# A change to a kernel

A Trainium2 kernel in raw Bass. Each change is traced through the code before it is run; then its result is given, and at the end why.

## The inputs

From the reference program:

~~~python
kernel_name = 'mk_seq_preln_d1_jaxref_r8_4eab13'
_drawn_inputs = setup_inputs
def setup_inputs(seed: int=0):
    np.random.seed(seed)
    _w = jnp.asarray
    def _L0_attn_setup():
        import jax, jax.numpy as jnp
        import numpy as np
        EMBED_DIM = 128
        BLOCK_SIZE = 256
        key = jax.random.key(seed)
        kx, kk, kq, kv = jax.random.split(key, 4)
        s = 1.0 / np.sqrt(EMBED_DIM)
        x = jax.random.normal(kx, (4, BLOCK_SIZE, EMBED_DIM), dtype=jnp.float32)
        Wk = jax.random.uniform(kk, (EMBED_DIM, EMBED_DIM), jnp.float32, -s, s)
        Wq = jax.random.uniform(kq, (EMBED_DIM, EMBED_DIM), jnp.float32, -s, s)
        Wv = jax.random.uniform(kv, (EMBED_DIM, EMBED_DIM), jnp.float32, -s, s)
        return {'x': x, 'Wk': Wk, 'Wq': Wq, 'Wv': Wv}
    _L0_attn_in = _L0_attn_setup()
    def _L0_ffn_setup():
        import jax, jax.numpy as jnp
        import numpy as np
        B, S, DIM = (2, 256, 128)
        HID = 256
        E, NSH, TOPK = (8, 2, 2)
        def _ffn(x, w1, w2, w3):
            return jax.nn.silu(x @ w1.T) * (x @ w3.T) @ w2.T
        key = jax.random.key(seed)
        ks = jax.random.split(key, 8)
        sc = 0.02
        return {'x': jax.random.normal(ks[0], (B, S, DIM), jnp.float32), 'router_w': jax.random.normal(ks[1], (E, DIM), jnp.float32) * sc, 'expert_bias': jnp.zeros((E,), jnp.float32), 'w1': jax.random.normal(ks[2], (E, HID, DIM), jnp.float32) * sc, 'w3': jax.random.normal(ks[3], (E, HID, DIM), jnp.float32) * sc, 'w2': jax.random.normal(ks[4], (E, DIM, HID), jnp.float32) * sc, 'sw1': jax.random.normal(ks[5], (NSH, HID, DIM), jnp.float32) * sc, 'sw3': jax.random.normal(ks[6], (NSH, HID, DIM), jnp.float32) * sc, 'sw2': jax.random.normal(ks[7], (NSH, DIM, HID), jnp.float32) * sc}
    _L0_ffn_in = _L0_ffn_setup()
    _d = {'L0_attn_x': _L0_attn_in['x'], 'L0_attn_Wk': _L0_attn_in['Wk'], 'L0_attn_Wq': _L0_attn_in['Wq'], 'L0_attn_Wv': _L0_attn_in['Wv'], 'L0_ffn_router_w': _L0_ffn_in['router_w'], 'L0_ffn_expert_bias': _L0_ffn_in['expert_bias'], 'L0_ffn_w1': _L0_ffn_in['w1'], 'L0_ffn_w3': _L0_ffn_in['w3'], 'L0_ffn_w2': _L0_ffn_in['w2'], 'L0_ffn_sw1': _L0_ffn_in['sw1'], 'L0_ffn_sw3': _L0_ffn_in['sw3'], 'L0_ffn_sw2': _L0_ffn_in['sw2']}
    _x0 = _d['L0_attn_x']
    _d['L0_attn_x'] = jax.random.normal(jax.random.fold_in(jax.random.key(seed), 1), (4, 1024, 128), dtype=_x0.dtype)
    del _x0
    return _d
def setup_inputs(seed=0):
    import zlib
    import numpy as np
    out = dict(_drawn_inputs(seed))
    spreads = {'L0_ffn_expert_bias': (0.0, 0.8)}
    factors = {'L0_ffn_router_w': 8.0,
     'L0_ffn_w1': 8.0,
     'L0_ffn_w3': 8.0,
     'L0_ffn_w2': 8.0,
     'L0_ffn_sw1': 4.847,
     'L0_ffn_sw3': 4.826,
     'L0_ffn_sw2': 4.836}
    for name, (base, spread) in spreads.items():
        noise = np.random.default_rng([zlib.crc32(name.encode()), seed]).standard_normal(out[name].shape)
        drawn = base * np.exp(spread * noise) if base else spread * noise
        out[name] = jnp.asarray(drawn.astype(out[name].dtype))
    for name, factor in factors.items():
        out[name] = (out[name] * factor).astype(out[name].dtype)
    return out
~~~

## The kernel

This version passes the check below. Parts that the changes do not touch are left out, as marked.

~~~python
from contextlib import ExitStack
import concourse.bass as bass
from concourse import mybir
F32 = mybir.dt.float32
F32R = mybir.dt.float32r
BF16 = mybir.dt.bfloat16
I32 = mybir.dt.int32
U32 = mybir.dt.uint32
ALU = mybir.AluOpType
ACT = mybir.ActivationFunctionType
AXX = mybir.AxisListType.X
P = 128
CREDIT = 3
EPS = 1e-5
MASKED = -3.0e38
def done(n):
    return n + 1 + CREDIT
class Own:
    def __init__(self, eng, sem):
        self.eng, self.sem, self.n = eng, sem, 0
    def inc(self, ins):
        self.n += 1
        ins.then_inc(self.sem, 1)
    def wait(self):
        self.eng.wait_ge(self.sem, self.n)
    def link(self, ins):
        self.inc(ins)
        self.wait()
def build(nc, x, small, wall, out, xbuf, ybuf, HID, E):
    B, T, C = x.shape
    NX = wall.shape[1]
    NSH = NX - E
    NTOK = B * T
    NT = NTOK // P
    TB = T // P
    NA = B * TB
    KTOP = 2
    REGION = NTOK + P
    ROW = C + 2
    SLOTS = 4 * -(-((KTOP * NTOK + E * (P - 1)) // P) // 4)
    PAIRS = SLOTS // 2
    SPARE = SLOTS - KTOP * NTOK // P
    GT = 4
    NG = NT // GT
    NB = 4
    WCOLS = 2 * HID + HID // P * C
    DOWN = 2 * HID
    VW = C + 4
    SCALE = float(C) ** -0.5
# ... lines 50 to 53 left out
    with ExitStack() as ctx:
        def sb(name, shape, dt=F32):
            return ctx.enter_context(nc.sbuf_tensor(name, shape, dt))
        def sem(name):
            return ctx.enter_context(nc.semaphore(name))
        x_all = sb("x_all", [P, NT, C])
        w_parts = sb("w_parts", [P, NX, 4, 2, P], F32R)
        w_dn = sb("w_dn", [P, NX, 2 * C])
        RAWS = 3
# ... lines 63 to 106 left out
        sil = [sb(f"sil{n}", [P, 512]) for n in range(2)]
        hs = [[a[:, h * 512:h * 512 + 512] for a in (prob, pT)[n] for h in range(2)] for n in range(2)]
        x2h = [sb(f"x2h{n}", [P, 512], F32R) for n in range(2)]
        x2l = [sb(f"x2l{n}", [P, 512], F32R) for n in range(2)]
# ... lines 111 to 130 left out
        ehid = [sb(f"ehid{n}", [P, 512]) for n in range(2)]
        ehT = [sb(f"ehT{n}", [P, 512]) for n in range(2)]
        yrow = [sb(f"yrow{n}", [P, 2, C]) for n in range(2)]
        yid = [sb(f"yid{n}", [P, 2], I32) for n in range(2)]
# ... lines 135 to 137 left out
        ps = ctx.enter_context(nc.psum_tensor("ps", [P, 8 * 512], F32))
        def bank(n, cols=512, first=0):
            return ps[:, n * 512 + first:n * 512 + first + cols]
        ORDER = [n // 2 if n % 2 == 0 else TB - 1 - n // 2 for n in range(TB)]
        TILES = [sorted(ORDER[0:GT]), sorted(ORDER[GT:TB])]
        def chunks(k):
            i = ORDER[k]
            return [(0, i + 1)] if k % 2 == 0 else [(0, 4), (4, i + 1)]
        CH = [sum(len(chunks(m)) for m in range(k)) for k in range(TB)]
        NCH = CH[-1] + len(chunks(TB - 1))
        def chunk_no(n, h):
            return NCH * (n // TB) + CH[n % TB] + h
        def chunk_bank(c):
            return (1, 4)[c % 2]
        def pick(a, g):
            a = a.rearrange("p (u v) w -> p u v w", v=2)
            return a[:, 0:4:3, :, :] if g % 2 == 0 else a[:, 1:3, :, :]
        def fours(a):
            return a.rearrange("p (u v w) -> p u v w", u=2, v=2)
        def unit_banks(n):
            return (2, 3) if n % 2 == 0 else (0, 1)
        def down_bank(g):
            return 4 if g % 2 == 0 else 6
        def halves(a, k):
            return a.rearrange("p (s h) -> p s h", s=2)[:, :, k * HID:(k + 1) * HID]
        def slots(a):
            return a.rearrange("p (s h) -> p s h", s=2)
        def pair_banks(par):
            return ps[:, (2 + 2 * par) * 512:(4 + 2 * par) * 512]
        def rstd_of(b):
            return rstd1[:, b, :] if b < 2 else rstd2[:, 2 * (b - 2), GT:GT + TB]
        def pow_cols(g):
            return GT + TB if g % 2 == 0 and g // 2 + 2 < B else GT
        def part(n, m, s):
            return w_parts[:, n, m, s, :]
        def alone(eng):
            eng.sem_inc(S["passed"], 1)
        s_x0 = [sem(f"s_xhead{n}") for n in range(2)]
        s_x = [sem(f"s_xin{n}") for n in range(B)]
        s_small = sem("s_small")
        s_w = sem("s_wall")
        s_raw = [sem(f"s_raw{n}") for n in range(RAWS)]
        s_pad0 = sem("s_pad0")
# ... lines 181 to 186 left out
        S = {n: sem("s_" + n) for n in (
            "pool own passed ident const whi wlo x2hi x2lo xlo "
            "mm mt st1 pow1 norm1d shift1 norm1 fill fo score nmax prob pT pTout pv x2 "
            "st2 pow2 norm2 t2 t2o row1 lg rt1 gap tanh rk rt2 "
            "gu silu mul dn addb "
            "padpos tabr tab tx xhi emeta eh esilu emul eth ehT ey eyout yid ysent yall fin").split()}
        def after(eng, name, n):
            if n >= 0:
                eng.wait_ge(S[name], n + 1)
        block = ctx.enter_context(nc.Block())
        def credit(eng, *which):
            for n in which:
                eng.sem_inc(S[n], CREDIT)
        @block.sync
        def _(sp):
# ... lines 202 to 207 left out
            for n in range(NX):
                after(sp, "wlo", n - RAWS)
                sp.dma_start(raw[n % RAWS][:].rearrange("p m c -> p (m c)"), wall[:, n, 0:DOWN]).then_inc(s_raw[n % RAWS], 16)
                if n == RAWS - 1:
                    sp.dma_start(w_dn[:], wall[:, :, DOWN:WCOLS]).then_inc(s_w, 16)
            sp.wait_ge(S["const"], 1)
            for n in range(8):
# ... lines 215 to 228 left out
            def load_slots(i, off):
                p, par = 2 * i + off, off % 2
                sp.wait_ge(S["tx"], done(p - 2))
                sp.wait_ge(S["emeta"], done(p - 2))
                for k in range(2):
                    r = sp.value_load(slot_ri[0:1, bass.ds(2 * p + k, 1)], min_val=0, max_val=E * REGION + 7 * P)
                    q = 2 * par + k
                    sp.dma_start(xg[:, q, :], xbuf[bass.ds(r, P), :]).then_inc(s_xg[q], 16)
# ... lines 237 to 250 left out
        def _(pl):
# ... lines 252 to 279 left out
            def row_names(b):
                for k in range(KTOP):
                    own.inc(pl.iota(xrow[k][b % 2][:, :, C].bitcast(I32), pattern=[[P, TB]], base=k * NTOK + b * T,
                                    channel_multiplier=1))
                own.wait()
# ... lines 285 to 299 left out
            def root(g):
                c = slice(0, pow_cols(g))
                after(pl, "st2", g)
                pl.tensor_tensor(rstd2[:, g, c], veps2[:, g, c], mhalf[:, c], ALU.pow).then_inc(S["pow2"], 1)
# ... lines 304 to 308 left out
            def send_y(i, off):
                p, par = 2 * i + off, off % 2
                pl.wait_ge(S["yid"], done(p))
                pl.wait_ge(S["eyout"], done(p))
                alone(pl)
                for k in range(2):
                    pl.indirect_dma_start(out=ybuf, out_offset=bass.IndirectOffsetOnAxis(ap=yid[par][:, k:k + 1], axis=0),
                                          in_=yrow[par][:, k, :], in_offset=None, bounds_check=KTOP * NTOK - 1,
                                          oob_is_err=False).then_inc(s_yw[2 * par + k], 16)
            def sent_y(i, off):
                for k in range(2):
                    pl.wait_ge(s_yw[2 * (off % 2) + k], (i + off // 2 + 1) * 16)
                pl.nop().then_inc(S["ysent"], 1)
# ... lines 322 to 332 left out
        def _(act):
            credit(act, "xhi", "esilu", "ehT")
            def fill_out(b, f):
                after(act, "fill", 6 * b + f)
                src = bank((5, 7, 0, 2, 1, 4)[f] if b == 0 else 5)
                if f < 4:
                    dst = (xT, yT)[f // 2][b % 2][:, f % 2 * 512:f % 2 * 512 + 512]
                    act.activation(dst, src, ACT.Copy).then_inc(S["fo"], 1)
                else:
                    dst = v_sb[b % 2][:, f % 2 * 4:f % 2 * 4 + 4, 0:C]
                    act.activation(dst, src.rearrange("p (t c) -> p t c", c=C), ACT.Copy).then_inc(S["fo"], 1)
            def normalise(b, first, last):
                if first == 0:
                    after(act, "shift1", b - 1)
                for t in range(first, last):
                    act.activation(xn[:, t, :], x_all[:, b * TB + t, :], ACT.Identity, bias=shift[b % 2][:, t:t + 1],
                                   scale=rstd_of(b)[:, t:t + 1]).then_inc(S["norm1"], 1)
            def exp(n):
                i, k = ORDER[n % TB], n % TB
                after(act, "nmax", n)
                act.activation(prob[k % 2][:, 0:(i + 1) * P], bank(2 * (k % 2), (i + 1) * P), ACT.Exp,
                               bias=nmax[:, n:n + 1]).then_inc(S["prob"], 1)
            def pT_out(n):
                if n < 0:
                    return
                for h, (j0, j1) in enumerate(chunks(n % TB)):
                    c = chunk_no(n, h)
                    after(act, "pT", c)
                    act.activation(pT[n % 2][:, j0 * P:j1 * P], bank(chunk_bank(c), (j1 - j0) * P),
                                   ACT.Copy).then_inc(S["pTout"], 1)
            def row_copy(g):
                b = g // 2
                after(act, "norm2", GT * g + GT - 1)
                act.activation(pick(xrow[1][b % 2][:, :, 0:C], g), pick(xrow[0][b % 2][:, :, 0:C], g), ACT.Copy).then_inc(S["row1"], 1)
            def t2_out(g):
                b = g // 2
                after(act, "t2", g)
                act.activation(pick(x2T[:, b * TB:(b + 1) * TB, :], g), fours(bank(7)), ACT.Copy).then_inc(S["t2o"], 1)
            def weights(g):
                b = g // 2
                after(act, "gap", g)
                for k in range(KTOP):
                    act.activation(pick(xrow[k][b % 2][:], g)[:, :, :, C + 1], gap[:, g, :].rearrange("p (u v) -> p u v", v=2),
                                   ACT.Tanh, scale=0.5 - k).then_inc(S["tanh"], 1)
            def weight_high(n):
                act.wait_ge(s_raw[n % RAWS], (n // RAWS + 1) * 16)
                act.activation(w_parts[:, n, :, 0, :], raw[n % RAWS][:], ACT.Copy).then_inc(S["whi"], 1)
            def x2_high(g):
                after(act, "t2o", 2 * (g // 2) + 1)
                act.activation(x2h[g % 2][:], x2T[:, g * GT:(g + 1) * GT, :].rearrange("p t c -> p (t c)"),
                               ACT.Copy).then_inc(S["x2hi"], 1)
            after(act, "mm", 0)
            act.activation(m_t[:], bank(6, C), ACT.Copy, scale=SCALE).then_inc(S["mt"], 1)
            for f in range(6):
                fill_out(0, f)
            for n in range(NA):
                b, k = n // TB, n % TB
                more = b + 1 < B
                if k == 1 and b:
                    weights(2 * b - 2)
                if k == 5 and b:
                    weights(2 * b - 1)
                if k % 2 == 0:
                    exp(n)
                if more and k >= 2:
                    fill_out(b + 1, k - 2)
                pT_out(n - 1)
                if k % 2:
                    exp(n)
                if more and k < 2:
                    normalise(b + 1, 4 * k, 4 * k + 4)
                if k == 3 and b:
                    t2_out(2 * b - 1)
                    row_copy(2 * b - 1)
                if k == 7:
                    t2_out(2 * b)
                    row_copy(2 * b)
                if 1 <= n <= NX:
                    weight_high(n - 1)
                if n >= NA - 2:
                    x2_high(n - NA + 2)
            def silu(g, u):
                n = 4 * g + u
                after(act, "gu", 2 * n)
                act.activation(sil[n % 2][:], bank(unit_banks(n)[0]), ACT.Silu).then_inc(S["silu"], 1)
            pT_out(NA - 1)
            weights(NG - 2)
            silu(0, 0)
            silu(0, 1)
            row_copy(NG - 1)
            silu(0, 2)
            t2_out(NG - 1)
            silu(0, 3)
            silu(1, 0)
            weights(NG - 1)
            silu(1, 1)
            x2_high(2)
            silu(1, 2)
            silu(1, 3)
            for g in range(2, NB):
                silu(g, 0)
                silu(g, 1)
                x2_high(g + 1)
                silu(g, 2)
                silu(g, 3)
            def x_out(i, off):
                p, par = 2 * i + off, off % 2
                act.wait_ge(S["tx"], done(p))
                act.wait_ge(S["eh"], done(p - 2))
                act.activation(gT_hi[par][:], bank(0, 2 * P), ACT.Copy).then_inc(S["xhi"], 1)
            def e_silu(i, off):
                p, par = 2 * i + off, off % 2
                act.wait_ge(S["eh"], done(p))
                act.wait_ge(S["emul"], done(p - 2))
                act.activation(slots(esil[par][:]), halves(pair_banks(par), 0), ACT.Silu).then_inc(S["esilu"], 1)
            def h_out(i, off):
                p, par = 2 * i + off, off % 2
                act.wait_ge(S["eth"], done(p))
                act.wait_ge(S["ey"], done(p - 2))
                act.activation(ehT[par][:], bank(1), ACT.Copy).then_inc(S["ehT"], 1)
            x_out(0, 0)
            x_out(0, 1)
            e_silu(0, 0)
            with act.Fori(0, PAIRS // 2 - 1) as i:
                x_out(i, 2)
                e_silu(i, 1)
                h_out(i, 0)
                x_out(i, 3)
                e_silu(i, 2)
                h_out(i, 1)
            e_silu(PAIRS // 2 - 1, 1)
            h_out(PAIRS // 2 - 1, 0)
            h_out(PAIRS // 2 - 1, 1)
            for g in range(NB, NG):
                silu(g, 0)
                silu(g, 1)
                if g + 1 < NG:
                    x2_high(g + 1)
                silu(g, 2)
                silu(g, 3)
        @block.vector
        def _(ve):
            credit(ve, "xlo", "emeta", "emul", "eyout", "yid")
            own = Own(ve, S["own"])
            def stats_1(b, first, last):
                for t in range(first, last):
                    own.inc(ve.bn_stats(stats[:, t, :], x_all[:, b * TB + t, :]))
            def aggr_1(first, last):
                own.wait()
                for t in range(first, last):
                    own.inc(ve.bn_aggr(mv[:, t, :], stats[:, t, :]))
                own.wait()
            def shift_1(b):
                ve.scalar_tensor_tensor(out=shift[b % 2][:], in0=mv[:, :, 0], scalar=-1.0, in1=rstd_of(b), op0=ALU.mult,
                                        op1=ALU.mult).then_inc(S["shift1"], 1)
            def row_max(n):
                i, k = ORDER[n % TB], n % TB
                after(ve, "score", n)
                ve.tensor_reduce(nmax[:, n:n + 1], bank(2 * (k % 2), (i + 1) * P), AXX, ALU.max, negate=True).then_inc(S["nmax"], 1)
            def add_attn(n):
                if n < 0:
                    return
                b, i = n // TB, ORDER[n % TB]
                g = 2 * b + (n % TB) // GT
                after(ve, "pv", n)
                own.link(ve.reciprocal(rinv[:, n:n + 1], bank(6, 1, C)))
                xt = x_all[:, b * TB + i, :]
                ve.scalar_tensor_tensor(out=xt, in0=bank(6, C), scalar=rinv[:, n:n + 1], in1=xt, op0=ALU.mult,
                                        op1=ALU.add).then_inc(S["x2"], 1)
                after(ve, "x2", n)
                own.inc(ve.bn_stats(stats2[g % 2][:, TILES[g % 2].index(i), :], xt))
            def aggr_2(g):
                m, extra = mv2[g % 2], pow_cols(g) > GT
                own.wait()
                for t in range(GT):
                    own.inc(ve.bn_aggr(m[:, t, :], stats2[g % 2][:, t, :]))
                if extra:
                    for t in range(TB):
                        own.inc(ve.bn_aggr(mv[:, t, :], stats[:, t, :]))
                own.wait()
                if extra:
                    own.inc(ve.tensor_scalar(veps2[:, g, GT:GT + TB], mv[:, :, 1], EPS, None, ALU.add))
                ve.tensor_scalar(veps2[:, g, 0:GT], m[:, :, 1], EPS, None, ALU.add).then_inc(S["st2"], 1)
            def norm_2(g):
                b = g // 2
                if g % 2 == 0 and b >= 2:
                    ve.wait_ge(s_rows[b - 2], TB * KTOP * 16)
                after(ve, "pow2", g)
                for t, tile in enumerate(TILES[g % 2]):
                    ve.tensor_scalar(xrow[0][b % 2][:, tile, 0:C], x_all[:, b * TB + tile, :], mv2[g % 2][:, t, 0:1],
                                     rstd2[:, g, t:t + 1], ALU.subtract, ALU.mult).then_inc(S["norm2"], 1)
            def top_two(g):
                after(ve, "lg", g)
                for t in range(GT):
                    own.inc(ve.max(top[:, t, :], bank(7, E, t * E)))
                own.wait()
                for t in range(GT):
                    own.inc(ve.max_index(topi[:, t, :], top[:, t, :], bank(7, E, t * E)))
                ve.tensor_tensor(gap[:, g, :], top[:, :, 0], top[:, :, 1], ALU.subtract).then_inc(S["gap"], 1)
                own.wait()
                h = hot[g % 2]
                own.link(ve.tensor_tensor(h[:], iota_e[:].unsqueeze(1).unsqueeze(1).broadcast_to([P, KTOP, GT, E]),
                                          topi[:, :, 0:KTOP].rearrange("p t k -> p k t").unsqueeze(3)
                                          .broadcast_to([P, KTOP, GT, E]), ALU.is_equal))
                ve.tensor_tensor(hot_b[g % 2][:], h[:, 0], h[:, 1], ALU.add).then_inc(S["rt1"], 1)
            def positions(g):
                after(ve, "rk", g)
                own.inc(ve.tensor_tensor(place[:], bank(7, GT * E).rearrange("p (t e) -> p t e", e=E),
                                         count[:, g:g + 1, :].broadcast_to([P, GT, E]), ALU.add))
                own.link(ve.tensor_tensor(count[:, g + 1, :], count[:, g, :], bank(7, E, GT * E), ALU.add))
                own.link(ve.tensor_tensor(picked[:], place[:].unsqueeze(1).broadcast_to([P, KTOP, GT, E]), hot[g % 2][:], ALU.mult))
                ve.tensor_reduce(pos[:, g, :], picked[:].rearrange("p k t e -> p (k t) e"), AXX, ALU.max).then_inc(S["rt2"], 1)
            def weight_rest(n):
                after(ve, "whi", n)
                ve.tensor_tensor(w_parts[:, n, :, 1, :], raw[n % RAWS][:], w_parts[:, n, :, 0, :].bitcast(F32),
                                 ALU.subtract).then_inc(S["wlo"], 1)
            def x2_rest(g):
                after(ve, "x2hi", g)
                ve.tensor_tensor(x2l[g % 2][:], x2T[:, g * GT:(g + 1) * GT, :].rearrange("p t c -> p (t c)"),
                                 x2h[g % 2][:].bitcast(F32), ALU.subtract).then_inc(S["x2lo"], 1)
# ... lines 553 to 572 left out
            for n in range(NA):
# ... lines 574 to 600 left out
                if 2 <= n <= NX + 1:
                    weight_rest(n - 2)
                if n == NA - 1:
                    x2_rest(0)
            def mul(g, u):
                n = 4 * g + u
                after(ve, "silu", n)
                after(ve, "gu", 2 * n + 1)
                ve.tensor_tensor(hs[g % 2][u], sil[n % 2][:], bank(unit_banks(n)[1]), ALU.mult).then_inc(S["mul"], 1)
            def add_shared(g):
                after(ve, "dn", g)
                xc = x_all[:, g * GT:(g + 1) * GT, :]
                ve.tensor_tensor(xc, xc, bank(down_bank(g)).rearrange("p (t c) -> p t c", c=C), ALU.add).then_inc(S["addb"], 1)
            def expert_ends():
                rows, tiles, ends = t8
                own.link(ve.tensor_tensor(rows[:], count[0:1, NG, :], region0[0:1, :], ALU.subtract))
                own.link(ve.tensor_scalar(t8i[:], rows[:], float(P - 1), None, ALU.add))
                own.link(ve.tensor_scalar(t8i[:], t8i[:], 7, None, ALU.arith_shift_right))
                own.link(ve.tensor_copy(tiles[:], t8i[:]))
                own.inc(ve.tensor_scalar(rows[:], tiles[:], -float(P), float(REGION), ALU.mult, ALU.add))
                own.link(ve.tensor_tensor(t64[:], lower[:], tiles[:].unsqueeze(1).broadcast_to([1, E, E]), ALU.mult))
                own.link(ve.tensor_reduce(ends[:], t64[:], AXX, ALU.add))
                own.link(ve.tensor_tensor(past[:], iota_s[:].unsqueeze(2).broadcast_to([1, SLOTS, E]),
                                          ends[:].unsqueeze(1).broadcast_to([1, SLOTS, E]), ALU.is_ge))
            def slot_rows():
                own.link(ve.tensor_tensor(past2[:], past[:], t8[0][:].unsqueeze(1).broadcast_to([1, SLOTS, E]), ALU.mult))
                own.link(ve.tensor_reduce(slot_t[:], past2[:], AXX, ALU.add))
                ve.scalar_tensor_tensor(out=slot_ri[:], in0=iota_s[:], scalar=float(P), in1=slot_t[:],
                                        op0=ALU.mult, op1=ALU.add).then_inc(S["tabr"], 1)
            def step_table():
                own.link(ve.memset(slot_w[:], 0.0))
                own.link(ve.tensor_reduce(slot_e[:], past[:], AXX, ALU.add))
                own.link(ve.tensor_scalar(slot_w[:, 2:2 + SLOTS], slot_e[:], float(E - 1), None, ALU.min))
                by_step = slot_w[:].rearrange("o (i s) -> o i s", s=4)
                L = PAIRS // 2
                own.link(ve.scalar_tensor_tensor(out=step_w[:], in0=by_step[:, 0:L, 1], scalar=8.0, in1=by_step[:, 0:L, 0],
                                                 op0=ALU.mult, op1=ALU.add))
                for s in range(2, 7):
                    own.link(ve.scalar_tensor_tensor(out=step_w[:], in0=by_step[:, s // 4:s // 4 + L, s % 4], scalar=float(8 ** s),
                                                     in1=step_w[:], op0=ALU.mult, op1=ALU.add))
                ve.scalar_tensor_tensor(out=step_wi[:], in0=by_step[:, 1:1 + L, 3], scalar=float(8 ** 7), in1=step_w[:],
                                        op0=ALU.mult, op1=ALU.add).then_inc(S["tab"], 1)
            add_attn(NA - 2)
            x2_rest(1)
            top_two(NG - 2)
            add_attn(NA - 1)
            aggr_2(NG - 1)
            positions(NG - 2)
            mul(0, 0)
            norm_2(NG - 1)
            mul(0, 1)
            mul(0, 2)
            top_two(NG - 1)
            mul(0, 3)
            mul(1, 0)
            positions(NG - 1)
            mul(1, 1)
            after(ve, "rt2", NG - 1)
            ve.tensor_copy(padpos[:], count[0:1, NG, :]).then_inc(S["padpos"], 1)
            add_shared(0)
            x2_rest(2)
            mul(1, 2)
            expert_ends()
            mul(1, 3)
            slot_rows()
            for g in range(2, NB):
                mul(g, 0)
                mul(g, 1)
                add_shared(g - 1)
                x2_rest(g + 1)
                if g == 2:
                    step_table()
                mul(g, 2)
                mul(g, 3)
            add_shared(NB - 1)
            def row_meta(i, off):
                p, par = 2 * i + off, off % 2
                for k in range(2):
                    ve.wait_ge(s_xg[2 * par + k], (i + off // 2 + 1) * 16)
                alone(ve)
                rows = xg[:, 2 * par:2 * par + 2, :]
                s = bass.ds(2 * p, 2)
                ve.tensor_copy(ids[:, s], rows[:, :, C].bitcast(I32))
                ve.tensor_scalar(wts[:, s], rows[:, :, C + 1], 0.5, 0.5, ALU.mult, ALU.add).then_inc(S["emeta"], 1)
            def x_rest(i, off):
                p, par = 2 * i + off, off % 2
                ve.wait_ge(S["xhi"], done(p))
                ve.tensor_tensor(gT_lo[par][:], bank(0, 2 * P), gT_hi[par][:].bitcast(F32), ALU.subtract).then_inc(S["xlo"], 1)
            def e_mul(i, off):
                p, par = 2 * i + off, off % 2
                ve.wait_ge(S["esilu"], done(p))
                ve.wait_ge(S["eth"], done(p - 2))
                ve.tensor_tensor(slots(ehid[par][:]), slots(esil[par][:]), halves(pair_banks(par), 1),
                                 ALU.mult).then_inc(S["emul"], 1)
            def y_out(i, off):
                p, par = 2 * i + off, off % 2
                s = bass.ds(2 * p, 2)
                ve.wait_ge(S["emeta"], done(p))
                ve.wait_ge(S["ysent"], done(p - 2))
                ve.wait_ge(S["ey"], done(p))
                alone(ve)
                ve.tensor_copy(yid[par][:], ids[:, s]).then_inc(S["yid"], 1)
                ve.tensor_tensor(yrow[par][:], bank(6 + par, 2 * C).rearrange("p (k c) -> p k c", c=C),
                                 wts[:, s].unsqueeze(2).broadcast_to([P, 2, C]), ALU.mult).then_inc(S["eyout"], 1)
            row_meta(0, 0)
            x_rest(0, 0)
            row_meta(0, 1)
            x_rest(0, 1)
            e_mul(0, 0)
            row_meta(0, 2)
            x_rest(0, 2)
            e_mul(0, 1)
            row_meta(0, 3)
            x_rest(0, 3)
            e_mul(0, 2)
            y_out(0, 0)
            with ve.Fori(1, PAIRS // 2 - 1) as i:
                row_meta(i, 2)
                x_rest(i, 2)
                e_mul(i, 1)
                y_out(i, -1)
# ... lines 722 to 725 left out
            L = PAIRS // 2 - 1
            e_mul(L, 1)
            y_out(L, -1)
            mul(NB, 0)
            y_out(L, 0)
            mul(NB, 1)
            y_out(L, 1)
            def add_y(n):
                xc = x_all[:, n * GT:(n + 1) * GT, :]
                ve.wait_ge(s_yb[0][n], 16)
                if n >= NB and n < NG - 1:
                    after(ve, "addb", n)
                own.link(ve.tensor_tensor(xc, xc, yb[0][n][:, :, :], ALU.add))
                ve.wait_ge(s_yb[1][n], 16)
                ins = ve.tensor_tensor(xc, xc, yb[1][n][:, :, :], ALU.add)
                if n < NG - 1:
                    ins.then_inc(S["fin"], 1)
                else:
                    own.link(ins)
            x2_rest(NB + 1)
            for u in range(2, 4):
                mul(NB, u)
            for g in range(NB + 1, NG):
                mul(g, 0)
                mul(g, 1)
                add_shared(g - 1)
                if g + 1 < NG:
                    x2_rest(g + 1)
                add_y(2 * (g - NB - 1))
                mul(g, 2)
                mul(g, 3)
                add_y(2 * (g - NB - 1) + 1)
            for n in range(2 * (NG - NB - 1), NG):
                add_y(n)
            add_shared(NG - 1)
            after(ve, "addb", NG - 1)
            ve.nop().then_inc(S["fin"], 1)
        @block.tensor
        def _(pe):
            credit(pe, "tx", "eh", "eth", "ey")
            def product(dst, a_hi, a_lo, b_hi, b_lo):
                pe.matmul(dst, a_lo, b_hi, start=True, stop=False)
                pe.matmul(dst, a_hi, b_lo, start=False, stop=False)
                return pe.matmul(dst, a_hi, b_hi, start=False, stop=True)
            def fill(b, f):
                dst = bank((5, 7, 0, 2, 1, 4)[f] if b == 0 else 5)
                xb = xT[b % 2]
                if b:
                    after(pe, "fo", 6 * b + f - 1)
                if f < 2:
                    if b == 0:
                        after(pe, "norm1d", 4 * f + 3)
                    else:
                        after(pe, "norm1", TB * (b - 1) + 4 * f + 3)
                    for j in range(4):
                        last = pe.transpose(dst[:, j * P:(j + 1) * P], xn[:, 4 * f + j, :], ident[:])
                elif f < 4:
                    if b == 0:
                        after(pe, "fo", f - 2)
                    last = pe.matmul(dst, m_t[:], xb[:, f % 2 * 512:f % 2 * 512 + 512], start=True, stop=True)
                else:
                    for j in range(4):
                        c = slice((f % 2 * 4 + j) * P, (f % 2 * 4 + j + 1) * P)
                        last = pe.matmul(dst[:, j * P:(j + 1) * P], xb[:, c], wv_t, start=True, stop=True)
                last.then_inc(S["fill"], 1)
            def score(n):
                b, k = n // TB, n % TB
# ... lines 793 to 803 left out
            def p_transpose(n):
                if n < 0:
                    return
                k = n % TB
                after(pe, "prob", n)
                for h, (j0, j1) in enumerate(chunks(k)):
                    c = chunk_no(n, h)
                    if c < 2:
                        after(pe, "fo", 4 + c)
                    after(pe, "pTout", c - 2)
                    for j in range(j0, j1):
                        last = pe.transpose(bank(chunk_bank(c), P, (j - j0) * P), prob[k % 2][:, j * P:(j + 1) * P], ident[:])
                    last.then_inc(S["pT"], 1)
            def pv(n):
                if n < 0:
                    return
                b, k = n // TB, n % TB
                i = ORDER[k]
                after(pe, "pTout", chunk_no(n, len(chunks(k)) - 1))
                if k < 2:
                    after(pe, "fo", 6 * b + 4 + k)
                after(pe, "x2", n - 1)
                for j in range(i + 1):
                    last = pe.matmul(bank(6, C + 1), pT[n % 2][:, j * P:(j + 1) * P], v_sb[b % 2][:, j, 0:C + 1],
                                     start=j == 0, stop=j == i)
                last.then_inc(S["pv"], 1)
            def t2(g):
                b = g // 2
                if g == 0:
                    after(pe, "fo", 1)
                after(pe, "rt2", g - 1)
                after(pe, "norm2", GT * g + GT - 1)
                for t, tile in enumerate(TILES[g % 2]):
                    last = pe.transpose(bank(7, P, t * P), xrow[0][b % 2][:, tile, 0:C], ident[:])
                last.then_inc(S["t2"], 1)
            def logits(g):
                b = g // 2
                after(pe, "t2o", g)
                pe.matmul(bank(7, GT * E), ones_f[:], bias_row, start=True, stop=False)
                for t, tile in enumerate(TILES[g % 2]):
                    last = pe.matmul(bank(7, E, t * E), x2T[:, b * TB + tile, :], router_t, start=False, stop=t == GT - 1)
                last.then_inc(S["lg"], 1)
            def ranks(g):
                after(pe, "rt1", g)
                hb = hot_b[g % 2]
                pe.matmul(bank(7, GT * E), upper_b[:], hb[:].rearrange("p t e -> p (t e)"), start=True, stop=False)
                for t in range(GT - 1):
                    pe.matmul(bank(7, (GT - 1 - t) * E, (t + 1) * E).rearrange("p (t e) -> p t e", e=E), ones_b[:],
                              hb[:, t:t + 1, :].broadcast_to([P, GT - 1 - t, E]), start=False, stop=t == GT - 2)
                for t in range(GT):
                    last = pe.matmul(bank(7, E, GT * E), ones_b[:], hb[:, t, :], start=t == 0, stop=t == GT - 1)
                last.then_inc(S["rk"], 1)
            pe.wait_ge(s_small, 16)
            pe.matmul(bank(6, C), wq_t, wk_t, start=True, stop=True).then_inc(S["mm"], 1)
# ... lines 858 to 863 left out
            pe.wait_ge(S["const"], 1)
            for n in range(NA):
                b, k = n // TB, n % TB
                score(n)
                if b + 1 < B and k >= 2:
                    fill(b + 1, k - 2)
                p_transpose(n - 1)
                if k == 0 and b:
                    logits(2 * b - 2)
                if k == 1 and b:
                    ranks(2 * b - 2)
                if k == 4 and b:
                    logits(2 * b - 1)
                if k == 5 and b:
                    ranks(2 * b - 1)
                if k == 3 and b:
                    t2(2 * b - 1)
                if k == 7:
                    t2(2 * b)
                pv(n - 2)
            def up(g, u):
                n = 4 * g + u
                after(pe, "mul", n - 2)
                after(pe, "x2lo", g)
                for m, bk in enumerate(unit_banks(n)):
                    xs, c = u // 2, 2 * m + u % 2
                    product(bank(bk), part(xs, c, 0), part(xs, c, 1), x2h[g % 2][:], x2l[g % 2][:]).then_inc(S["gu"], 1)
            def down(g):
                after(pe, "mul", 4 * g + 3)
                after(pe, "addb", g - 2)
                for t in range(GT):
                    for u in range(4):
                        c = u % 2 * C
                        last = pe.matmul(bank(down_bank(g), C, t * C), hs[g % 2][u][:, t * P:(t + 1) * P],
                                         w_dn[:, u // 2, c:c + C], start=u == 0, stop=u == 3)
                last.then_inc(S["dn"], 1)
            logits(NG - 2)
            p_transpose(NA - 1)
            pe.wait_ge(s_w, 16)
            after(pe, "wlo", NX - 1)
            up(0, 0)
            pv(NA - 2)
            after(pe, "pTout", chunk_no(NA - 1, 1))
            up(0, 1)
            pv(NA - 1)
            ranks(NG - 2)
            up(0, 2)
            t2(NG - 1)
            up(0, 3)
            logits(NG - 1)
            up(1, 0)
            up(1, 1)
            ranks(NG - 1)
            down(0)
            up(1, 2)
            up(1, 3)
            after(pe, "x2", NA - 1)
            for g in range(2, NB):
                up(g, 0)
                up(g, 1)
                down(g - 1)
                up(g, 2)
                up(g, 3)
            down(NB - 1)
            def expert(word, off, k):
                return bass.ds(pe.snap((word >> (3 * (2 + 2 * off + k))) & 7), 1)
            def x_transpose(i, off):
                p, par = 2 * i + off, off % 2
                for k in range(2):
                    pe.wait_ge(s_xg[2 * par + k], (i + off // 2 + 1) * 16)
                pe.wait_ge(S["xlo"], done(p - 1))
                for k in range(2):
                    last = pe.transpose(bank(0, P, k * P), xg[:, 2 * par + k, 0:C], ident[:])
                last.then_inc(S["tx"], 1)
            def e_up(i, off, word):
                p, par = 2 * i + off, off % 2
                pe.wait_ge(S["xlo"], done(p))
                pe.wait_ge(S["emul"], done(p - 2))
                alone(pe)
                for k in range(2):
                    ex, c = expert(word, off, k), slice(k * P, (k + 1) * P)
                    w = [w_parts[:, NSH:NX, :, s, :][:, ex, :, :].rearrange("p o m c -> p (o m) c") for s in range(2)]
                    dst = bank(2 + 2 * par + k).rearrange("p (m c) -> p m c", c=P)
                    last = product(dst, gT_hi[par][:, c], gT_lo[par][:, c], w[0], w[1])
                last.then_inc(S["eh"], 1)
            def h_transpose(i, off):
                p, par = 2 * i + off, off % 2
                pe.wait_ge(S["emul"], done(p))
                pe.wait_ge(S["ehT"], done(p - 1))
                for j in range(4):
                    last = pe.transpose(bank(1, P, j * P), ehid[par][:, j * P:(j + 1) * P], ident[:])
                last.then_inc(S["eth"], 1)
            def e_down(i, off, word):
                p, par = 2 * i + off, off % 2
                pe.wait_ge(S["ehT"], done(p))
                pe.wait_ge(S["eyout"], done(p - 2))
                alone(pe)
                for k in range(2):
                    e = expert(word, off, k)
                    for j in range(2):
                        w = w_dn[:, NSH:NX, j * C:(j + 1) * C]
                        last = pe.matmul(bank(6 + par, C, k * C), ehT[par][:, (2 * k + j) * P:(2 * k + j + 1) * P],
                                         w[:, e, :].rearrange("p o c -> p (o c)"), start=j == 0, stop=j == 1)
                last.then_inc(S["ey"], 1)
            def step_word(i):
                return pe.value_load(step_wi[0:1, bass.ds(i, 1)])
            pe.wait_ge(S["tab"], 1)
            after(pe, "addb", NB - 1)
            x_transpose(0, 0)
            x_transpose(0, 1)
            word = step_word(0)
            e_up(0, 0, word)
            x_transpose(0, 2)
            e_up(0, 1, word)
            h_transpose(0, 0)
            x_transpose(0, 3)
            e_up(0, 2, word)
            h_transpose(0, 1)
            e_down(0, 0, word)
            with pe.Fori(1, PAIRS // 2 - 1) as i:
                word = step_word(i)
                x_transpose(i, 2)
                e_up(i, 1, word)
                h_transpose(i, 0)
                e_down(i, -1, word)
                x_transpose(i, 3)
                e_up(i, 2, word)
                h_transpose(i, 1)
                e_down(i, 0, word)
            L = PAIRS // 2 - 1
            word = step_word(L)
            e_up(L, 1, word)
            h_transpose(L, 0)
            e_down(L, -1, word)
            pe.wait_ge(S["emul"], done(2 * L))
            up(NB, 0)
            h_transpose(L, 1)
            e_down(L, 0, word)
            pe.wait_ge(S["ehT"], done(2 * L + 1))
            up(NB, 1)
            e_down(L, 1, word)
            pe.wait_ge(S["emul"], done(2 * L + 1))
            up(NB, 2)
            up(NB, 3)
            pe.wait_ge(S["eyout"], done(2 * L + 1))
            for g in range(NB + 1, NG):
                up(g, 0)
                up(g, 1)
                down(g - 1)
                up(g, 2)
                up(g, 3)
            down(NG - 1)
def kernel(**inputs):
    import numpy as np
    import concourse.bacc as bacc
    from concourse.bass_utils import run_bass_kernel_spmd
    nc = bacc.Bacc("TRN2", target_bir_lowering=False, num_devices=1)
    up1 = np.concatenate([inputs["L0_ffn_sw1"], inputs["L0_ffn_w1"]], 0)
    up3 = np.concatenate([inputs["L0_ffn_sw3"], inputs["L0_ffn_w3"]], 0)
    down = np.concatenate([inputs["L0_ffn_sw2"], inputs["L0_ffn_w2"]], 0)
    nx, hid, dim = up1.shape
    cols = (up1.transpose(2, 0, 1), up3.transpose(2, 0, 1),
            down.reshape(nx, dim, hid // P, P).transpose(3, 0, 2, 1).reshape(P, nx, -1))
    experts = inputs["L0_ffn_w1"].shape[0]
    bias = np.zeros((dim, 4 * experts), np.float32)
    bias[0] = np.tile(inputs["L0_ffn_expert_bias"], 4)
    small = np.concatenate([inputs["L0_attn_Wq"], inputs["L0_attn_Wk"], np.transpose(inputs["L0_attn_Wv"]),
                            np.transpose(inputs["L0_ffn_router_w"]), bias], 1)
    arrays = {"x": np.ascontiguousarray(inputs["L0_attn_x"]), "small": np.ascontiguousarray(small),
              "wall": np.ascontiguousarray(np.concatenate(cols, 2))}
    args = [nc.dram_tensor(name, a.shape, mybir.dt.from_np(a.dtype), kind="ExternalInput").ap()
            for name, a in arrays.items()]
    shape = arrays["x"].shape
    tokens = shape[0] * shape[1]
    out = nc.dram_tensor("out", shape, F32, kind="ExternalOutput").ap()
    xbuf = nc.dram_tensor("xbuf", (experts * (tokens + P) + 8 * P, shape[2] + 2), F32).ap()
    ybuf = nc.dram_tensor("ybuf", (2 * tokens, shape[2]), F32).ap()
    build(nc, *args, out, xbuf, ybuf, hid, experts)
    r = run_bass_kernel_spmd(nc, [arrays], core_ids=[0])
    return r.results[0]["out"]
~~~

## The check

Each version is built for the chip and then run in the instruction-level simulator with its race detector on. The run must end, and the outputs must be finite and agree with the reference within bounds. A version can fail by a data race, a semaphore race, a deadlock, NaN or inf, wrong values, a read of memory that it has not written, or a refusal by the build. The simulator fills memory that was never written with NaN and refuses most reads of bytes that still belong to an earlier tile.

## Change 1, to the kernel above

~~~diff
--- before.py
+++ after.py
@@ -155,9 +155,9 @@
         def fours(a):
             return a.rearrange("p (u v w) -> p u v w", u=2, v=2)
         def unit_banks(n):
-            return (2, 3) if n % 2 == 0 else (0, 1)
+            return (2, 3) if n % 2 == 0 else (6, 7) if n == 4 * NB - 1 else (0, 5)
         def down_bank(g):
-            return 4 if g % 2 == 0 else 6
+            return 4 if g % 2 == 0 else 1
         def halves(a, k):
             return a.rearrange("p (s h) -> p s h", s=2)[:, :, k * HID:(k + 1) * HID]
         def slots(a):
@@ -417,24 +417,24 @@
                 act.activation(sil[n % 2][:], bank(unit_banks(n)[0]), ACT.Silu).then_inc(S["silu"], 1)
             pT_out(NA - 1)
             weights(NG - 2)
-            silu(0, 0)
-            silu(0, 1)
+            for u in range(4):
+                silu(0, u)
             row_copy(NG - 1)
-            silu(0, 2)
             t2_out(NG - 1)
-            silu(0, 3)
             silu(1, 0)
-            weights(NG - 1)
             silu(1, 1)
             x2_high(2)
             silu(1, 2)
+            weights(NG - 1)
             silu(1, 3)
             for g in range(2, NB):
                 silu(g, 0)
                 silu(g, 1)
-                x2_high(g + 1)
+                if g + 1 < NB:
+                    x2_high(g + 1)
                 silu(g, 2)
                 silu(g, 3)
+            x2_high(NB)
             def x_out(i, off):
                 p, par = 2 * i + off, off % 2
                 act.wait_ge(S["tx"], done(p))
@@ -462,10 +462,13 @@
                 h_out(i, 1)
             e_silu(PAIRS // 2 - 1, 1)
             h_out(PAIRS // 2 - 1, 0)
+            silu(NB, 0)
             h_out(PAIRS // 2 - 1, 1)
+            silu(NB, 1)
             for g in range(NB, NG):
-                silu(g, 0)
-                silu(g, 1)
+                if g > NB:
+                    silu(g, 0)
+                    silu(g, 1)
                 if g + 1 < NG:
                     x2_high(g + 1)
                 silu(g, 2)
@@ -641,38 +644,39 @@
                 ve.scalar_tensor_tensor(out=step_wi[:], in0=by_step[:, 1:1 + L, 3], scalar=float(8 ** 7), in1=step_w[:],
                                         op0=ALU.mult, op1=ALU.add).then_inc(S["tab"], 1)
             add_attn(NA - 2)
-            x2_rest(1)
             top_two(NG - 2)
+            mul(0, 0)
             add_attn(NA - 1)
             aggr_2(NG - 1)
+            mul(0, 1)
             positions(NG - 2)
-            mul(0, 0)
             norm_2(NG - 1)
-            mul(0, 1)
             mul(0, 2)
-            top_two(NG - 1)
+            x2_rest(1)
             mul(0, 3)
             mul(1, 0)
+            top_two(NG - 1)
+            add_shared(0)
+            mul(1, 1)
+            x2_rest(2)
+            mul(1, 2)
             positions(NG - 1)
-            mul(1, 1)
             after(ve, "rt2", NG - 1)
             ve.tensor_copy(padpos[:], count[0:1, NG, :]).then_inc(S["padpos"], 1)
-            add_shared(0)
-            x2_rest(2)
-            mul(1, 2)
+            mul(1, 3)
             expert_ends()
-            mul(1, 3)
-            slot_rows()
             for g in range(2, NB):
                 mul(g, 0)
+                if g == 2:
+                    slot_rows()
                 mul(g, 1)
                 add_shared(g - 1)
-                x2_rest(g + 1)
+                if g + 1 < NB:
+                    x2_rest(g + 1)
+                mul(g, 2)
                 if g == 2:
                     step_table()
-                mul(g, 2)
                 mul(g, 3)
-            add_shared(NB - 1)
             def row_meta(i, off):
                 p, par = 2 * i + off, off % 2
                 for k in range(2):
@@ -706,6 +710,8 @@
             x_rest(0, 0)
             row_meta(0, 1)
             x_rest(0, 1)
+            add_shared(NB - 1)
+            x2_rest(NB)
             e_mul(0, 0)
             row_meta(0, 2)
             x_rest(0, 2)
@@ -743,20 +749,19 @@
                 else:
                     own.link(ins)
             x2_rest(NB + 1)
-            for u in range(2, 4):
-                mul(NB, u)
+            mul(NB, 2)
+            mul(NB, 3)
+            rows = 0
             for g in range(NB + 1, NG):
-                mul(g, 0)
-                mul(g, 1)
-                add_shared(g - 1)
-                if g + 1 < NG:
-                    x2_rest(g + 1)
-                add_y(2 * (g - NB - 1))
-                mul(g, 2)
-                mul(g, 3)
-                add_y(2 * (g - NB - 1) + 1)
-            for n in range(2 * (NG - NB - 1), NG):
-                add_y(n)
+                for u in range(4):
+                    mul(g, u)
+                    if u == 1:
+                        add_shared(g - 1)
+                        if g + 1 < NG:
+                            x2_rest(g + 1)
+                    elif rows < NG:
+                        add_y(rows)
+                        rows += 1
             add_shared(NG - 1)
             after(ve, "addb", NG - 1)
             ve.nop().then_inc(S["fin"], 1)
@@ -888,43 +893,44 @@
                 for m, bk in enumerate(unit_banks(n)):
                     xs, c = u // 2, 2 * m + u % 2
                     product(bank(bk), part(xs, c, 0), part(xs, c, 1), x2h[g % 2][:], x2l[g % 2][:]).then_inc(S["gu"], 1)
-            def down(g):
-                after(pe, "mul", 4 * g + 3)
-                after(pe, "addb", g - 2)
+            def down(n):
+                g, u = n // 4, n % 4
+                after(pe, "mul", n)
+                if u == 0:
+                    after(pe, "addb", g - 2)
+                c = u % 2 * C
                 for t in range(GT):
-                    for u in range(4):
-                        c = u % 2 * C
-                        last = pe.matmul(bank(down_bank(g), C, t * C), hs[g % 2][u][:, t * P:(t + 1) * P],
-                                         w_dn[:, u // 2, c:c + C], start=u == 0, stop=u == 3)
-                last.then_inc(S["dn"], 1)
+                    last = pe.matmul(bank(down_bank(g), C, t * C), hs[g % 2][u][:, t * P:(t + 1) * P],
+                                     w_dn[:, u // 2, c:c + C], start=u == 0 and t == 0, stop=u == 3 and t == GT - 1)
+                if u == 3:
+                    last.then_inc(S["dn"], 1)
             logits(NG - 2)
             p_transpose(NA - 1)
-            pe.wait_ge(s_w, 16)
             after(pe, "wlo", NX - 1)
             up(0, 0)
             pv(NA - 2)
-            after(pe, "pTout", chunk_no(NA - 1, 1))
             up(0, 1)
             pv(NA - 1)
             ranks(NG - 2)
+            pe.wait_ge(s_w, 16)
             up(0, 2)
+            down(0)
+            up(0, 3)
+            down(1)
             t2(NG - 1)
-            up(0, 3)
+            up(1, 0)
+            down(2)
             logits(NG - 1)
-            up(1, 0)
             up(1, 1)
+            down(3)
+            up(1, 2)
+            down(4)
             ranks(NG - 1)
-            down(0)
-            up(1, 2)
             up(1, 3)
-            after(pe, "x2", NA - 1)
-            for g in range(2, NB):
-                up(g, 0)
-                up(g, 1)
-                down(g - 1)
-                up(g, 2)
-                up(g, 3)
-            down(NB - 1)
+            down(5)
+            for n in range(8, 4 * NB):
+                up(n // 4, n % 4)
+                down(n - 2)
             def expert(word, off, k):
                 return bass.ds(pe.snap((word >> (3 * (2 + 2 * off + k))) & 7), 1)
             def x_transpose(i, off):
@@ -968,13 +974,15 @@
             def step_word(i):
                 return pe.value_load(step_wi[0:1, bass.ds(i, 1)])
             pe.wait_ge(S["tab"], 1)
-            after(pe, "addb", NB - 1)
             x_transpose(0, 0)
+            down(4 * NB - 2)
+            down(4 * NB - 1)
+            word = step_word(0)
             x_transpose(0, 1)
-            word = step_word(0)
             e_up(0, 0, word)
             x_transpose(0, 2)
             e_up(0, 1, word)
+            after(pe, "addb", NB - 1)
             h_transpose(0, 0)
             x_transpose(0, 3)
             e_up(0, 2, word)
@@ -999,20 +1007,18 @@
             up(NB, 0)
             h_transpose(L, 1)
             e_down(L, 0, word)
-            pe.wait_ge(S["ehT"], done(2 * L + 1))
             up(NB, 1)
             e_down(L, 1, word)
-            pe.wait_ge(S["emul"], done(2 * L + 1))
             up(NB, 2)
+            pe.wait_ge(S["ehT"], done(2 * L + 1))
+            down(4 * NB)
             up(NB, 3)
-            pe.wait_ge(S["eyout"], done(2 * L + 1))
-            for g in range(NB + 1, NG):
-                up(g, 0)
-                up(g, 1)
-                down(g - 1)
-                up(g, 2)
-                up(g, 3)
-            down(NG - 1)
+            down(4 * NB + 1)
+            for n in range(4 * NB + 4, 4 * NG):
+                up(n // 4, n % 4)
+                down(n - 2)
+            down(4 * NG - 2)
+            down(4 * NG - 1)
 def kernel(**inputs):
     import numpy as np
     import concourse.bacc as bacc
~~~

### Trace

1. The hunks, in order.
 - `unit_banks`: odd units move from banks (0,1) to (0,5), and unit 15 to (6,7). `down_bank` for odd g moves from 6 to 1.
 - ACT: the silu, row_copy, t2_out, weights and x2_high calls are reordered. `x2_high(NB)` follows the g=2..3 loop. `silu(NB,0)` and `silu(NB,1)` move around the last `h_out`.
 - Vector: `mul`, `x2_rest`, `top_two`, `positions`, `add_shared` and the table builders are reordered. `add_shared(NB-1)` and `x2_rest(NB)` move past `x_rest(0,1)`. The tail becomes a counter loop over `add_y(rows)`.
 - PE: `down` goes per unit, with one start per bank. The waits `pTout`, `x2` NA-1, `emul` and `eyout` are removed. `addb` NB-1 moves to just before `h_transpose(0,0)`.

2. Constants: B=4, T=1024, TB=8, NA=32, NG=8, NB=4, GT=4. `ORDER` is [0,7,1,6,2,5,3,4] and NCH=12. SLOTS is 72, PAIRS is 36 and L is 17.

3. Banks at the end of attention. Does `up(0,0)` overwrite banks 2 and 3 while `exp(31)` reads them? `p_transpose(31)` waits `prob` 31 earlier on PE, and that exp followed `nmax` 31. Unit 1 takes banks 0 and 5. Bank 0 was read by `exp(30)`, which is covered by `p_transpose(30)`. Bank 5 held fill 23, and `pv(25)` waited `fo` 23.

4. `down(0)` writes bank 4, which chunk 47 used. `pv(31)` waits `pTout` 47 and stands before `down(0)`. That wait also covers chunk 46 in bank 1. The removed `pTout` wait is therefore replaced.

5. Accumulation in `down`. For u=0, t=0 the start clears the whole bank's bits. For t=1..3 the bits are clear, so those matmuls overwrite, and units 1..3 add. The Trainium skill's PSUM page describes this idiom of one `first_mm` per bank with disjoint columns. Nothing else writes bank 4 between `down(0)` and `down(3)`, nor bank 1 between `down(4)` and `down(7)`. In group 3, only `x_transpose(0,0)` falls between `down(13)` and `down(14)`, and it writes bank 0.

6. Unit 15 in banks 6 and 7. `up(3,3)` waits `mul` 13. On Vector that follows `add_attn(31)`, which waits `x2` 31, and the explicit `after(ve, "rt2", NG - 1)`. Both banks are free. `e_down(0,0)` follows `down(15)`, which waited `mul` 15.

7. Expert entry. `x_transpose(0,0)` needs bank 0, last read by `mul` 13, and `down(13)` waited for that. `e_up(0,0)` needs banks 2 and 3, covered by `mul` 14. `e_up(0,1)` needs bank 4, read by `add_shared(2)`. Vector, whose queue the PSUM page calls strict FIFO, issues `add_shared(2)` before `mul` 15, and `down(15)` waits for 15. Bank 1 is written by `h_transpose(0,0)` after the moved `addb` NB-1 wait.

8. SBUF reuse. `x2_high(2)` follows `silu(1,1)`, which waits gu >= 11, so all eight products of group 0 are done. `x2_high(4)` follows `silu(3,3)`, so the group 2 units are done. `hs[0]` lies over prob, and `mul(0,0)` needs gu from `up(0,0)`, issued after `p_transpose(31)`. `hs[1]` lies over pT, and `mul(1,0)` comes after `pv(31)`. `mul` 8 rewrites `hs[0][0]` after `up(8)`, which is behind `down(0)`.

9. Does the first reordered stretch lock? `pv(31)` waits `x2` 30, and `add_attn(30)` comes first on Vector. `up(2)` needs `mul` 0, which needs `silu` 0 after `weights(6)`, whose gap comes from the preceding `top_two(6)`. `t2(7)` needs `rt2` 6 and `norm2` 31, both before `mul` 2. `up(4)` needs `x2lo` 1, signalled after `mul` 2. `add_shared(0)` needs `down(3)`, which needs only `mul` 3. `positions(7)` needs `ranks(7)`, after `down(4)`, which needs `mul` 4. Everything advances.

10. Expert entry progress. `x_rest(0,0)` needs the transpose on PE that comes before `down(14)`. `add_shared(3)` needs dn 3, from `down(15)`, which waits only on `mul` 15. `x2_rest(4)` has `x2_high(4)`, issued by ACT before `x_out(0,0)`. No cycle.

11. Exit from the experts. `up(16)` waits `emul` of pair 34 for banks 2 and 3. `up(17)` uses 0 and 5: bank 5 is covered by `h_transpose(L,1)`'s wait on `emul` of pair 35, and bank 0 by `xlo` of pair 35 in `e_up(L,1)`. ACT runs `h_out` for pair 34, `silu` 16, `h_out` for pair 35, `silu` 17. Vector's `mul` 16 and `mul` 17 match that order. `down(20)` writes bank 1 after the `ehT` wait for pair 35 and after `addb` 3.

12. The `add_y` loop, run by hand from rows=0. The code is `if u == 1: add_shared(g - 1)` and `elif rows < NG: add_y(rows)`.
 - g=5: u0 `add_y(0)`, u1 `add_shared(4)`, u2 `add_y(1)`, u3 `add_y(2)`.
 - g=6: u0 `add_y(3)`, u1 `add_shared(5)`, u2 `add_y(4)`, u3 `add_y(5)`.
 - g=7: u0 `add_y(6)`, u1 `add_shared(6)`, u2 `add_y(7)`.

13. Inside `add_y`: `if n >= NB and n < NG - 1: after(ve, "addb", n)`, a wait for n+1. `add_y(4)` needs 5, and `add_shared(0..5)` have issued, so 6 is reachable. `add_y(5)` needs 6, which is also met. `add_y(6)` needs 7. Only `add_shared` increments `addb`, once per g, and `addb` is in no `credit` list. By g=7, u=0 only `add_shared(0)` to `add_shared(5)` have issued, which makes 6.

14. Could the seventh increment come from elsewhere? It belongs to `add_shared(6)`, which is behind the waiting `add_y(6)` on the same Vector queue. The omitted Vector lines near the expert loop precede this tail, and a further increment would upset the `addb` counts used throughout. In the earlier code all `add_y` calls from 6 onwards came after the g loop, where `add_shared(6)` had already run, so the wait was satisfied there.

15. Consequence: Vector stops at addb >= 7 with the value 6. PE then runs out too: `up(30)` waits `mul` 28, which was issued, but `up(31)` waits `mul` 29, which never comes. `fin` never reaches its last values.

16. Weighing: the bank moves and removed waits are each closed by a line. The self-wait in `add_y(6)` holds on every schedule and depends on no timing. The forecast is a hang late in the run, or its detection beforehand.

Verdict before the run: it deadlocks (chance of passing: 3 in 100).

### Result

The version deadlocked.

~~~text
DeadlockException: Deadlock detected!
simulate(): machine quiescent with 7 timeline(s) still parked — deadlock:
  Core 0: DVE waits for an instruction of its own.
  The program has branches, so an instruction said to be still to come may never run.
  Core 0: DVE is stuck at I-2205 (TensorTensor, kernel.py:744): s_addb (Sem184) is 6 and must be >= 7. DVE I-2213 (TensorTensor, kernel.py:616) would add 1, but comes 5 instructions after this wait, on the same engine; 1 more instruction would add to it.
  Core 0: SP is stuck at I-392 (DMACopy, kernel.py:248): s_fin (Sem201) is 6 and must be >= 7. DVE I-2208 (TensorTensor, kernel.py:746) would add 1, but comes 2 instructions after I-2205, where DVE is stuck; 1 more instruction would add to it.
  Core 0: PE is stuck at I-4079 (EventSemaphore, just before kernel.py:772): s_mul (Sem182) is 29 and must be >= 30. DVE I-2211 (TensorTensor, kernel.py:612) would add 1, but comes 4 instructions after I-2205, where DVE is stuck; 2 more instructions would add to it.
  Core 0: PL is stuck at I-4115 (EventSemaphore): barrier_Pool_Activation_PE_DVE_SP_gather (Sem96) is 0 and must be >= 4. PE I-4108 (Drain, just after kernel.py:903) would add 1, but comes 20 instructions after I-4079, where PE is stuck; 3 more instructions would add to it.
  Core 0: ACT is stuck at I-1203 (Activation, kernel.py:417): s_gu (Sem180) is 62 and must be >= 63. PE I-4082 (Matmult, kernel.py:774) would add 1, but comes 3 instructions after I-4079, where PE is stuck; 1 more instruction would add to it.
~~~

## Trying a fix

Steps 12 to 15 found this fault. I-2205 is `add_y(6)` at g=7, u=0, needing `s_addb` 7 with 6 present; I-2213, five instructions later on DVE, is `add_shared(6)`. The `s_fin`, `s_mul` and `s_gu` waits follow. A repair can place that call after `add_shared(6)`.

~~~diff
--- before.py
+++ after.py
@@ -760,5 +760,5 @@
                         if g + 1 < NG:
                             x2_rest(g + 1)
-                    elif rows < NG:
+                    elif rows < NG and (u > 0 or rows < g - 1):
                         add_y(rows)
                         rows += 1
~~~

Only g=7, u=0 now skips its call. Unit 2 then issues `add_y(6)` after `add_shared(6)`, and unit 3 issues `add_y(7)`, so all eight still run in order. `add_shared(6)` needs `down(27)`, whose last wait is `mul` 27, already issued by then. Calls 4 and 5 keep their satisfied waits. The remaining risk is a race in the last units or the final stores, which the hang kept from running. Chance of passing: 88 in 100.

The patched version passed the check.

The run confirms that the hang is gone and that the stretch behind it, the last units and the final stores, passes; it was not run on a chip. The patch cures the fault. It gives up one slot, the `add_y` call at g=7, u=0; the other calls before it keep theirs, and the bank moves and the per-unit `down` stay. No hunk was tested alone.

## Why change 1 failed

A wait for at least a count is met only by increments that have arrived or can still arrive, and an in-order queue cannot issue an increment that stands behind its own wait. The rule comes from the code and the message. Before the change the last rows stood after the whole g loop. On a chip (not run) the same wait would hang, since the Trainium skill's PSUM page calls the VectorE queue strict FIFO.

The trace in hindsight. The trace's forecast was right. Steps 12 and 13 decided it by running the `rows` counter against the `addb` count.

Step 7 is false in "bank 0, last read by `mul` 13". `mul` reads `unit_banks(n)[1]`, which is bank 5; bank 0 is read by `silu(3,1)`. The order still holds, because `mul` 13 waits for that silu.

Step 9 is incomplete in "needs only `mul` 3". That is the only wait of `down(3)` itself, but on PE the call also stands behind `logits(NG - 1)`, which waits for t2o 7. The run got past it.

Step 14 leaned in part on left-out Vector lines; the printed count of 6 settles that doubt. The patched version then passed with the other moves of the change in place, which agrees with step 16.

To carry over. When calls that wait are repacked into a loop beside calls that increment the same semaphore on the same engine, tabulate every trip's required and reached count, including where in the trip each call falls.
